# A change to a kernel

A Trainium2 kernel in raw Bass. Each change is traced through the code before it is run; then its result is given, and at the end why.

## The inputs

The reference program's inputs, by name, type and shape:

~~~text
x: float32 [4, 256, 256]
ctx_2048: float32 [4, 256, 256]
mask_BxSxS2_ff0: float32 [4, 256, 256]
L0_attn_Wqkv: float32 [256, 2560]
L0_attn_Wo: float32 [2048, 256]
L0_xattn_wq: float32 [256, 256]
L0_xattn_bq: float32 [256]
L0_xattn_wk: float32 [256, 256]
L0_xattn_bk: float32 [256]
L0_xattn_wv: float32 [256, 256]
L0_xattn_bv: float32 [256]
L0_xattn_wo: float32 [256, 256]
L0_xattn_bo: float32 [256]
L0_ffn_Wr: float32 [16, 256]
L0_ffn_br: float32 [16]
L0_ffn_W1: float32 [1024, 256]
L0_ffn_W2: float32 [256, 1024]
~~~

## The kernel

This version passes the check below. Parts that the changes do not touch are left out, as marked.

~~~python
from contextlib import ExitStack
import numpy as np
import concourse.bass as bass
from concourse import mybir
F32 = mybir.dt.float32
F32R = mybir.dt.float32r
BF16 = mybir.dt.bfloat16
ACT = mybir.ActivationFunctionType
ALU = mybir.AluOpType
AX_X = mybir.AxisListType.X
P = 128
B, T, C = 4, 256, 256
TT = T // P
CK = C // P
NH, NKV, HD = 16, 2, 128
PAIRS = NH // 2
QUADS = NH // 4
SCALE = 0.08838834764831845
SOFTCAP = 30.0
XH, XD = 16, C // 16
# ... lines 21 to 27 left out
NBANK = 7
# ... lines 29 to 32 left out
PW = (NH + 2 * NKV) * HD // PIECES
def rotate_ops(b):
    ops = [("split_x", 0)]
    for i in range(PAIRS + 1):
        if b == 0 and (i == 0 or i % 2 and i < PAIRS - 1):
            ops += [("piece", 0), ("piece", 1)] if i == 0 else [("piece", (i + 3) // 2)]
        ops.append(("rot", i))
    return [(kind, b, i, 0) for kind, i in ops]
def score_ops(b):
    ops = []
    for j in range(PAIRS):
        ops += [("near", j)] + [("far", j // 2)] * (j % 2)
    return [(kind, b, i, 0) for kind, i in ops]
def mix_ops(b):
    ops = [("val", 0)]
    for j in range(PAIRS + 2):
        if j < PAIRS:
            ops += [("mix", 2 * j), ("mix", 2 * j + 1)]
        if 0 <= j - 1 < PAIRS:
            ops.append(("turn", j - 1))
        if 0 <= j - 2 < PAIRS:
# ... lines 54 to 60 stand in the diff
    for g in range(QUADS):
        ops += [("turn_p", 2 * g), ("turn_p", 2 * g + 1)]
        if g + 1 < QUADS:
            ops.append(("xscore", g + 1))
        if g + 2 < QUADS:
            ops.append(("turn_q", g + 2))
        ops.append(("xmix", g))
    ops += [("turn_o", 0), ("quant_o", 0), ("turn_ox", 0), ("outproj", 0)]
    return [(kind, b, i, t) for kind, i in ops]
def network_ops(b, t):
    ops = [("turn_z", 0), ("route", 0), ("turn_r", 0), ("turn_m", 0), *(("hidden", i) for i in range(HPARTS)), ("ffn", 0)]
# ... lines 72 to 87 stand in the diff
    past = lambda kind, b, i, n: (kind, b, i, 0) if i >= 0 else (kind, b - 1, i + n, 0)
# ... lines 89 to 105 stand in the diff
        "query": [("turn_x", b, 0, t), ("turn_k", b, QUADS - 1, 0)],
        "turn_q": [("query", b, 0, t), ("xscore", b, i - 2, t)],
        "xscore": [("turn_q", b, i, t), ("turn_k", b, i, 0)],
        "turn_p": [("xscore", b, i // 2, t)],
        "xmix": [("turn_p", b, 2 * i, t), ("turn_p", b, 2 * i + 1, t)],
        "turn_o": [("xmix", b, QUADS - 1, t)],
        "quant_o": [("turn_o", b, 0, t)],
        "turn_ox": [("quant_o", b, 0, t)],
        "outproj": [("turn_ox", b, 0, t), ("ffn", b - 2, 0, t)],
        "turn_z": [("outproj", b, 0, t)],
        "route": [("turn_z", b, 0, t)],
        "turn_r": [("route", b, 0, t)],
        "turn_m": [("turn_r", b, 0, t)],
        "hidden": [("turn_m", b, 0, t)],
        "ffn": [("hidden", b, n, t) for n in range(HPARTS)],
    }
    return [s for s in table.get(kind, []) if s[1] >= 0 and s[2] >= 0]
def make_plan():
    every = range(B)
    streams = [("context", [op for b in every for op in context_ops(b)]),
               *(("cross", [op for b in every for op in cross_ops(b, t)]) for t in range(TT)),
               *(("network", [op for b in every for op in network_ops(b, t)]) for t in range(TT)),
               ("mix", [op for b in every for op in mix_ops(b)]),
# ... lines 129 to 137 stand in the diff
            if op[0] == "turn_p" and op[2] % 2 and engine == "A":
                engine, length = "D", 600
            if engine == "P" and op[0] in BANKS and len(released) >= NBANK:
                now = max(now, released[BANKS[op[0]] - NBANK - 1] + HOP)
            now = max(now, after[engine])
            start = now if start is None else start
            now += length
            after[engine] = now
            if engine != "P" and release is None:
                release = now
            now += HOP
        return start, now - HOP, after, release
    while any(ops for _, ops in streams):
        ready = []
        for rank, (name, ops) in enumerate(streams):
            if ops and all(s in end for s in sources(ops[0])):
# ... lines 154 to 163 stand in the diff
       "attn": NH, "attn_T": PAIRS, "projected": PAIRS, "ln1": 8, "rstd1": 1, "kv": 8, "k_T": QUADS}
PER_TILE = {"ln2": 6, "ln3": 5, "rstd2": 1, "rstd3": 1, "y1_bias": 1, "quant_y": 6, "quant_o": 6, "y_T": 1,
            "query": 4, "q_T": QUADS, "xmasked": 6 * QUADS, "xexp": 4 * QUADS, "probs_T_even": QUADS,
            "probs_T_odd": QUADS, "xout": QUADS, "xattn": 2, "o_T": 1, "z_T": 1, "logits": 1, "route": 11,
            "route_exp": 1, "mask_T": 1, "gelu": HPARTS, "masked": HPARTS, "stored": 16}
def build_decoder(nc, x, xT, ctxT, mask, wqkv, wo, wkvT, xwq, xwo, xbias, wrT, br, w1T, w2T,
                  cos, sin, ident, out):
    plan = make_plan()
    where = {}
    n_uses = 0
    for kind, b, i, t in plan:
        for k in range(BANKS.get(kind, 0)):
            where[kind, b, i, t, k] = n_uses
            n_uses += 1
    used = sorted(where, key=where.get)
    with ExitStack() as ctx:
        def sb(name, shape, dt=F32, parts=P):
            return ctx.enter_context(nc.sbuf_tensor(name, [parts, *shape], dt))
        def sem(name):
            return ctx.enter_context(nc.semaphore(name))
        banks = [ctx.enter_context(nc.psum_tensor(f"bank{i}", [P, 512], F32)) for i in range(NBANK)]
        acc = ctx.enter_context(nc.psum_tensor("acc", [P, TT, C], F32))
        stage = sb("stage", [3, CK, PW])
        wq_hi = sb("wqkv_hi", [CK, PIECES * PW], F32R)
        wq_lo = sb("wqkv_lo", [CK, PIECES * PW], F32R)
        wo_s = sb("wo_s", [NH, C])
        wkv_s = sb("wkv_s", [CK, 2 * C])
        w1_s = sb("w1_s", [CK, HID])
        w2_s = sb("w2_s", [HT, C])
        wr_s = sb("wr_s", [CK, NBLK])
        br_s = sb("br_s", [1], parts=NBLK)
        xw_T = sb("xw_T", [2, CK, C], BF16)
        xw_scale = sb("xw_scale", [2, C])
        bias_s = sb("bias_s", [4, C])
# ... lines 198 to 204 left out
        xT_s = sb("xT_s", [CK, T])
        x_hi, x_lo = sb("x_hi", [CK, T], F32R), sb("x_lo", [CK, T], F32R)
# ... lines 207 to 215 left out
        y1 = sb("y1", [2, TT, C])
        ctx_s = sb("ctx_s", [CK, T])
        mask_s = sb("mask_s", [TT, T])
        parts = sb("parts", [TT, XH, 4, XD], F32R)
        kS = sb("kS", [QUADS, 2, T], F32R)
# ... lines 221 to 225 left out
        xo_T = sb("xo_T", [TT, QUADS, P])
        xrec = sb("xrec", [2, XH])
        q_tmp = sb("q_tmp", [TT, C])
        q_int = sb("q_int", [TT, C], BF16)
        q_intT = sb("q_intT", [TT, CK, P], BF16)
        q_amax, q_scale, q_rs = sb("q_amax", [TT]), sb("q_scale", [TT]), sb("q_rs", [TT])
        z_T = sb("z_T", [TT, CK, P])
# ... lines 233 to 242 left out
        z1, y3 = (flat[:, (HT + CK * n) * T:(HT + CK * (n + 1)) * T].rearrange("p (t c) -> p t c", t=TT)
                  for n in range(2))
        z = [sb("z", [TT, C])[:], z1]
# ... lines 246 to 256 left out
        piece_hi, piece_lo = sem("piece_hi"), sem("piece_lo")
        consts_set, bias_scaled = sem("consts_set"), sem("bias_scaled")
        quant_w, scale_diag, xw_T_done, xw_scale_done = (sem("quant_w"), sem("scale_diag"),
# ... lines 260 to 265 left out
        def bank(kind, b, i=0, t=0, k=0):
            return banks[where[kind, b, i, t, k] % NBANK]
        def wait_filled(eng, kind, b, i=0, t=0, k=0):
            if b >= 0:
                eng.wait_ge(filled, where[kind, b, i, t, k] + 1)
        tiles = [(k, i) for k, _, i, _ in score_ops(0)]
        tile_at = {t: n for n, t in enumerate(tiles)}
        def released(key):
            kind, b, i, t, k = key
            table = {
                "rot": ("roped", 3 * i + 2), "val": ("values", 0),
                "near": ("capped", tile_at.get(("near", i))), "far": ("capped", tile_at.get(("far", i))),
                "mix": ("attn", i), "turn": ("attn_T", i), "ctx": ("kv", 4 * i + 1), "turn_x": ("y_T", 0),
                "query": ("query", 0), "turn_k": ("k_T", i), "turn_q": ("q_T", i),
                "xscore": ("xmasked", 6 * i + 3 * k + 1),
                "turn_p": ("probs_T_odd" if i % 2 else "probs_T_even", i // 2), "xmix": ("xout", i),
                "turn_o": ("xattn", 1), "turn_ox": ("o_T", 0), "outproj": ("ln2", 0),
# ... lines 283 to 289 stand in the diff
        block = ctx.enter_context(nc.Block())
        @block.sync
        def _(sp):
            rows = lambda a: a.rearrange("(k p) n -> p k n", p=P)
            order = [PIECES - 1, *range(PIECES - 1)]
            def load_tokens(b):
                if b == 1:
                    sp.wait_ge(quant_w, 14)
                for t in range(TT):
                    wait_for(sp, "ln2", b - 2, 1, t)
                sp.dma_start(y1[:, b % 2], rows(x[b])).then_inc(xtok_in, 16)
            def load_context(b):
                wait_filled(sp, "ctx", b - 1, 1)
                sp.dma_start(ctx_s[:], rows(ctxT[b])).then_inc(ctx_in, 16)
            def load_mask(b):
                for t in range(TT):
                    wait_for(sp, "xmasked", b - 1, 6 * QUADS - 2, t)
# ... lines 307 to 312 left out
            for n, c in enumerate(order[1:], start=1):
                if n >= 3:
                    sp.wait_ge(piece_lo, n - 2)
                sp.dma_start(stage[:, n % 3], rows(wqkv[:, c * PW:(c + 1) * PW])).then_inc(piece_in[n], 16)
            sp.dma_start(wo_s[:], rows(wo)).then_inc(wo_in, 16)
            load_tokens(0)
            for w, a in enumerate((xwq, xwo)):
                sp.dma_start((z[0], y1[:, 1])[w], rows(a)).then_inc(xw_in, 16)
            sp.dma_start(bias_s[:].rearrange("p a c -> p (a c)"), xbias.partition_broadcast(P)).then_inc(xbias_in, 16)
            sp.dma_start(wkv_s[:], rows(wkvT)).then_inc(wkv_in, 16)
            load_context(0)
            load_mask(0)
            sp.dma_start(w1_s[:], rows(w1T)).then_inc(ffn_in, 16)
            sp.dma_start(w2_s[:], rows(w2T)).then_inc(ffn_in, 16)
            sp.dma_start(wr_s[:], rows(wrT)).then_inc(route_in, 16)
            sp.dma_start(br_s[:], br).then_inc(route_in, 16)
            done = set()
# ... lines 330 to 336 stand in the diff
                elif kind == "ctx" and i == TT - 1 and b + 1 < B:
                    load_context(b + 1)
                elif kind == "xscore" and i == QUADS - 1 and both and b + 1 < B:
                    load_mask(b + 1)
                elif kind == "ffn":
                    wait_for(sp, "ln3", b, 4, t)
                    sp.dma_start(out[b, t * P:(t + 1) * P, :], y3[:, t, :]).then_inc(sig["stored", t], 16)
            for t in range(TT):
                sp.wait_ge(sig["stored", t], 16 * B)
        @block.tensor
        def _(pe):
            mm, transpose = nc.tensor.matmul, nc.tensor.transpose
            def claim(kind, b, i=0, t=0, k=0):
                n = where[kind, b, i, t, k]
                if n >= NBANK:
                    pe.wait_ge(*released(used[n - NBANK]))
                return banks[n % NBANK]
            def three_pass(ps, lhs, rhs, k, last):
                for n, (i, j) in enumerate(((0, 0), (0, 1), (1, 0))):
                    ins = mm(ps, lhs[i], rhs[j], start=(k == 0 and n == 0), stop=(last and n == 2))
                return ins
            def rot(b, i):
                ps = claim("rot", b, i)
                wait_for(pe, "x_lo", b)
                pe.wait_ge(piece_lo, 1 if i == 0 else 2 + (i - 1) // 2)
                for m in range(2):
                    c0 = (NH + m if i == 0 else 2 * i - 2 + m) * HD
                    for k in range(CK):
                        w = [a[:, k, c0:c0 + HD] for a in (wq_hi, wq_lo)]
                        ins = three_pass(ps[:, m * T:(m + 1) * T], w, [x_hi[:, k, :], x_lo[:, k, :]], k, k == CK - 1)
                ins.then_inc(filled, 1)
# ... lines 368 to 373 stand in the diff
                        xk = [a[:, k, t * P:(t + 1) * P] for a in (x_hi, x_lo)]
                        w = [a[:, k, c0:c0 + NKV * HD] for a in (wq_hi, wq_lo)]
                        ins = three_pass(ps[:, t * C:(t + 1) * C], xk, w, k, k == CK - 1)
                ins.then_inc(filled, 1)
            def near(b, j):
                ps = claim("near", b, j)
                wait_for(pe, "rotated", b, j + 1)
                mm(ps[:, :], k_T[:, j // 4, 0:P], q_T[:, j % 4].rearrange("p h q -> p (h q)"),
                   start=True, stop=True).then_inc(filled, 1)
            def far(b, i):
                ps = claim("far", b, i)
                wait_for(pe, "rotated", b, 2 * i + 2)
                s = (2 * i) % 4
# ... lines 387 to 389 left out
            def mix(b, i):
                j, t = divmod(i, 2)
                ps = claim("mix", b, i)
                wait_for(pe, "values", b)
                wait_for(pe, "causal", b, tile_at["near", j])
                if t:
                    wait_for(pe, "causal", b, tile_at["far", j // 2])
# ... lines 397 to 404 left out
            def turn(b, j):
                ps = claim("turn", b, j)
                wait_for(pe, "attn", b, 2 * j + 1)
                for m in range(2):
                    for t in range(TT):
                        ins = transpose(ps[:, m * T + t * P:m * T + (t + 1) * P], a_s[:, j % 2, t, m, :], ident_s[:])
                ins.then_inc(filled, 1)
            def proj(b, j):
                wait_for(pe, "attn_T", b, j)
                if j == 0:
                    wait_for(pe, "ln1", b - 1, 0)
                    if b == 0:
                        pe.wait_ge(wo_in, 16)
                for t in range(TT):
                    for m in range(2):
                        ins = mm(acc[:, t, :], a_T[:, j % 2, m, t * P:(t + 1) * P], wo_s[:, 2 * j + m, :],
# ... lines 421 to 435 stand in the diff
                ins.then_inc(filled, 1)
            def context(b, t):
                ps = claim("ctx", b, t)
                pe.wait_ge(ctx_in, 16 * (b + 1))
                pe.wait_ge(wkv_in, 16)
                for k in range(CK):
                    ins = mm(ps[:, :], ctx_s[:, k, t * P:(t + 1) * P], wkv_s[:, k, :], start=(k == 0), stop=(k == CK - 1))
                ins.then_inc(filled, 1)
            def turn_ints(kind, b, t, signal):
                ps = claim(kind, b, 0, t)[:].bitcast(BF16)
                wait_for(pe, signal, b, 5, t)
                for k in range(CK):
                    ins = transpose(ps[:, k * P:(k + 1) * P], q_int[:, t, k * P:(k + 1) * P], identb_s[:])
                ins.then_inc(filled, 1)
            def int_product(kind, b, t, signal, w):
                ps = claim(kind, b, 0, t)
# ... lines 452 to 454 left out
                for k in range(CK):
                    ins = mm(ps[:, 0:C], q_intT[:, t, k, :], xw_T[:, w, k, :], start=(k == 0), stop=(k == CK - 1))
# ... lines 457 to 459 left out
            def turn_k(b, g):
                ps = claim("turn_k", b, g)
# ... lines 462 to 466 left out
            def turn_q(b, g, t):
                ps = claim("turn_q", b, g, t)
# ... lines 469 to 472 left out
            def xscore(b, g, t):
                ps = [claim("xscore", b, g, t, m) for m in range(2)]
# ... lines 475 to 482 left out
            def turn_p(b, i, t):
                ps = claim("turn_p", b, i, t)
# ... lines 485 to 491 left out
            def xmix(b, g, t):
                ps = claim("xmix", b, g, t)
# ... lines 494 to 501 left out
            def turn_o(b, t):
                ps = claim("turn_o", b, 0, t)
                wait_for(pe, "xout", b, QUADS - 1, t)
                for g in range(QUADS):
                    ins = transpose(ps[:, g * P:(g + 1) * P], xo_T[:, t, g, :], ident_s[:])
                ins.then_inc(filled, 1)
            def turn_z(b, t):
                ps = claim("turn_z", b, 0, t)
                wait_for(pe, "ln2", b, 5, t)
                for k in range(CK):
                    ins = transpose(ps[:, k * P:(k + 1) * P], z[b % 2][:, t, k * P:(k + 1) * P], ident_s[:])
                ins.then_inc(filled, 1)
            def route(b, t):
                ps = claim("route", b, 0, t)
# ... lines 516 to 518 left out
                for k in range(CK):
                    ins = mm(ps[0:NBLK, 0:P], wr_s[:, k, :], z_T[:, t, k, :], start=(k == 0), stop=(k == CK - 1))
                ins.then_inc(filled, 1)
            def turn_r(b, t):
                ps = claim("turn_r", b, 0, t)
                wait_for(pe, "logits", b, 0, t)
                transpose(ps[:, 0:NBLK], lg_T[:, t * P:(t + 1) * P], ident_s[0:NBLK, 0:NBLK]).then_inc(filled, 1)
            def turn_m(b, t):
                ps = claim("turn_m", b, 0, t)[:].bitcast(BF16)
                wait_for(pe, "route", b, 10, t)
                transpose(ps[0:NBLK, 0:P], keep[:, t, :], identb_s[:]).then_inc(filled, 1)
            def hidden(b, part, t):
# ... lines 531 to 533 left out
                ps = claim("hidden", b, part, t, 0)
                for m in range(n):
                    for k in range(CK):
                        ins = mm(ps[:, m * P:(m + 1) * P], w1_s[:, k, (n * part + m) * P:(n * part + m + 1) * P],
                                 z_T[:, t, k, :], start=(k == 0), stop=(k == CK - 1))
                ins.then_inc(filled, 1)
                ps = claim("hidden", b, part, t, 1)
# ... lines 541 to 545 left out
            def ffn(b, t):
                ps = claim("ffn", b, 0, t)
                wait_for(pe, "masked", b, HPARTS - 1, t)
                for n in range(HT):
                    ins = mm(ps[:, 0:C], g_T[:, t, n, :], w2_s[:, n, :], start=(n == 0), stop=(n == HT - 1))
                ins.then_inc(filled, 1)
            pe.wait_ge(tables_in, 48)
            pe.wait_ge(consts_set, CONSTS)
            for kind, b, i, t in plan:
                if kind == "rot":
                    rot(b, i)
                elif kind == "val":
                    val(b)
                elif kind == "near":
                    near(b, i)
                elif kind == "far":
                    far(b, i)
                elif kind == "mix":
                    mix(b, i)
                elif kind == "turn":
# ... lines 566 to 573 stand in the diff
                    turn_ints(kind, b, t, "quant_y")
                elif kind == "query":
                    int_product(kind, b, t, "y_T", 0)
                elif kind == "turn_k":
                    turn_k(b, i)
                elif kind == "turn_q":
                    turn_q(b, i, t)
                elif kind == "xscore":
                    xscore(b, i, t)
                elif kind == "turn_p":
                    turn_p(b, i, t)
                elif kind == "xmix":
                    xmix(b, i, t)
# ... lines 587 to 590 left out
                elif kind == "outproj":
                    int_product(kind, b, t, "o_T", 1)
                elif kind == "turn_z":
                    turn_z(b, t)
                elif kind == "route":
                    route(b, t)
                elif kind == "turn_r":
                    turn_r(b, t)
                elif kind == "turn_m":
                    turn_m(b, t)
                elif kind == "hidden":
                    hidden(b, i, t)
                elif kind == "ffn":
                    ffn(b, t)
        @block.scalar
        def _(act):
            activation, copy = nc.scalar.activation, nc.scalar.copy
            def evacuate(dst, src, kind, b, i, t, name):
                wait_filled(act, kind, b, i, t)
                copy(dst, src).then_inc(sig[name, t], 1)
            def split_piece(n):
                act.wait_ge(piece_in[n], 16)
                c = PIECES - 1 if n == 0 else n - 1
                copy(wq_hi[:, :, c * PW:(c + 1) * PW], stage[:, n % 3]).then_inc(piece_hi, 1)
            def split_x(b):
                act.wait_ge(x_in, 16 * (b + 1))
                wait_filled(act, "rot", b - 1, PAIRS)
                copy(x_hi[:], xT_s[:]).then_inc(sig["x_hi", 0], 1)
            def val(b):
                wait_filled(act, "val", b)
                wait_filled(act, "mix", b - 1, NH - 1)
                copy(v_s[:, :, :, 0:HD], bank("val", b)[:].rearrange("p (t g d) -> p t g d", t=TT, g=NKV))\
# ... lines 623 to 626 left out
            def score(kind, b, i):
                n = tile_at[kind, i]
                if kind == "near":
                    dst = p_near[:, i % NEAR].rearrange("p h q -> p (h q)")
                    prev = (b, 2 * (i - NEAR) + 1) if i >= NEAR else (b - 1, 2 * range(i, PAIRS, NEAR)[-1] + 1)
                else:
                    dst = p_far[:, i % 2].rearrange("p h q -> p (h q)")
                    prev = (b, 4 * (i - 2) + 3) if i >= 2 else (b - 1, 4 * (i + QUADS - 2) + 3)
                wait_filled(act, "mix", *prev)
                wait_filled(act, kind, b, i)
                activation(dst, bank(kind, b, i)[:], ACT.Tanh, scale=SCALE / SOFTCAP).then_inc(sig["capped", 0], 1)
                wait_for(act, "capped", b, n)
                activation(dst, dst, ACT.Exp, scale=SOFTCAP).then_inc(sig["expd", 0], 1)
            def turn(b, j):
                if j < 2:
                    wait_for(act, "projected", b - 1, PAIRS - 2 + j)
# ... lines 643 to 651 stand in the diff
                    wait_filled(act, "xscore", b - 1, g, t, 1)
                evacuate(kS[:, g].rearrange("p a k -> p (a k)"), bank("turn_k", b, g)[:], "turn_k", b, g, 0, "k_T")
            def turn_q(b, g, t):
                wait_filled(act, "xscore", *((b, g - 2) if g >= 2 else (b - 1, g + QUADS - 2)), t, 1)
                evacuate(qS[:, t, g % 2].rearrange("p a q -> p (a q)"), bank("turn_q", b, g, t)[:, 0:2 * P],
                         "turn_q", b, g, t, "q_T")
            def xexp(b, g, t):
                for m in range(2):
                    wait_for(act, "xmasked", b, 6 * g + 3 * m + 2, t)
                    for m2 in range(2):
                        activation(xs[:, t, m, m2, :], xs[:, t, m, m2, :], ACT.Exp, bias=xneg[:, t, m, m2:m2 + 1])\
                            .then_inc(sig["xexp", t], 1)
            def turn_p(b, i, t):
                g, m = divmod(i, 2)
                if m == 0:
                    wait_filled(act, "xmix", *((b, g - 1) if g else (b - 1, QUADS - 1)), t)
                    evacuate(xp_T[:, t, 0].rearrange("p m k q -> p (m k q)"), bank("turn_p", b, i, t)[:],
                             "turn_p", b, i, t, "probs_T_even")
            def route_exp(b, t):
                wait_for(act, "route", b, 1, t)
                activation(prob[:, t, :], r_in[:, t, :], ACT.Exp).then_inc(sig["route_exp", t], 1)
            def hidden(b, part, t):
                wait_filled(act, "ffn", b - 1, 0, t)
                n = HT // HPARTS
                wait_filled(act, "hidden", b, part, t, 0)
                activation(g_T[:, t, n * part:n * (part + 1), :].rearrange("p h n -> p (h n)"),
                           bank("hidden", b, part, t, 0)[:], ACT.Gelu).then_inc(sig["gelu", t], 1)
            for kind, b, i, t in plan:
                if kind == "split_x":
                    split_x(b)
                elif kind == "piece":
                    split_piece(i)
                elif kind == "val":
                    val(b)
                elif kind in ("near", "far"):
# ... lines 687 to 694 stand in the diff
                    turn_q(b, i, t)
                elif kind == "xscore":
                    xexp(b, i, t)
                elif kind == "turn_p":
                    turn_p(b, i, t)
                elif kind == "turn_x":
                    evacuate(q_intT[:, t].rearrange("p k q -> p (k q)"), bank(kind, b, 0, t)[:].bitcast(BF16)[:, 0:CK * P],
                             kind, b, 0, t, "y_T")
                elif kind == "turn_ox":
                    evacuate(q_intT[:, t].rearrange("p k q -> p (k q)"), bank(kind, b, 0, t)[:].bitcast(BF16)[:, 0:CK * P],
                             kind, b, 0, t, "o_T")
                elif kind == "xmix":
                    wait_filled(act, "turn_o", b - 1, 0, t)
                    evacuate(xo_T[:, t, i, :], bank(kind, b, i, t)[:, 0:P], kind, b, i, t, "xout")
                elif kind == "turn_z":
                    wait_filled(act, "hidden", b - 1, HPARTS - 1, t, 0)
                    evacuate(z_T[:, t].rearrange("p k q -> p (k q)"), bank(kind, b, 0, t)[:, 0:CK * P], kind, b, 0, t, "z_T")
                elif kind == "route":
                    wait_filled(act, "turn_r", b - 1, 0, t)
                    wait_filled(act, kind, b, 0, t)
                    activation(lg_T[:, t * P:(t + 1) * P], bank(kind, b, 0, t)[0:NBLK, 0:P], ACT.Identity, bias=br_s[:])\
                        .then_inc(sig["logits", t], 1)
                elif kind == "turn_r":
                    route_exp(b, t)
                elif kind == "turn_m":
                    wait_filled(act, "hidden", b - 1, HPARTS - 1, t, 1)
                    evacuate(keep_T[:, t * P:(t + 1) * P], bank(kind, b, 0, t)[0:NBLK, :].bitcast(BF16)[:, 0:P],
                             kind, b, 0, t, "mask_T")
                elif kind == "hidden":
                    hidden(b, i, t)
        @block.vector
        def _(dve):
# ... lines 727 to 735 left out
            def split_piece(n):
# ... lines 737 to 739 left out
                v.tensor_tensor(wq_lo[:, :, cols], stage[:, n % 3], wq_hi[:, :, cols].bitcast(F32), ALU.subtract)\
                    .then_inc(piece_lo, 1)
            def split_x(b):
                wait_for(dve, "x_hi", b)
                v.tensor_tensor(x_lo[:], xT_s[:], x_hi[:].bitcast(F32), ALU.subtract).then_inc(sig["x_lo", 0], 1)
            def rope(b, i):
                ps = bank("rot", b, i)[:].rearrange("p (h q) -> p h q", h=2)
# ... lines 747 to 749 left out
                if i == 0:
                    wait_filled(dve, "far", b - 1, QUADS - 1)
                    dst = k_T[:]
                else:
                    j = i - 1
                    wait_filled(dve, "far", *((b, (j - 4) // 2) if j >= 4 else (b - 1, (j + PAIRS - 4) // 2)))
                    dst = q_T[:, j % 4]
                wait_filled(dve, "rot", b, i)
                c, s = (a[:].unsqueeze(1).to_broadcast([P, 2, T]) for a in (cos_s, sin_s))
                v.tensor_tensor(dst, ps, c, ALU.mult).then_inc(sig["roped", 0], 1)
                lower, upper = slice(0, HD // 2), slice(HD // 2, HD)
                t = rope_t[:, n % 2]
                v.tensor_tensor(t[lower], ps[upper], s[upper], ALU.mult).then_inc(sig["roped", 0], 1)
                v.tensor_tensor(t[upper], ps[lower], s[lower], ALU.mult).then_inc(sig["roped", 0], 1)
            def mix(b, i):
                j, t = divmod(i, 2)
                wait_filled(dve, "mix", b, i)
# ... lines 767 to 770 left out
                ps = bank("mix", b, i)[:, 0:2 * (HD + 1)].rearrange("p (h d) -> p h d", h=2)
# ... lines 772 to 774 left out
                v.tensor_tensor(a_s[:, j % 2, t], ps[:, :, 0:HD], rec.to_broadcast([P, 2, HD]), ALU.mult)\
                    .then_inc(sig["attn", 0], 1)
            def layer_norm(n, b, do, done, h, y, tiles, t=0):
# ... lines 778 to 787 left out
                for a in tiles:
                    do(v.tensor_scalar(y[:, a, :], h[:, a, :], moments[n][:, a, 0:1], rstd[n][:, a:a + 1],
                                       ALU.subtract, ALU.mult))
            def norm1(b):
# ... lines 792 to 795 left out
                do(v.tensor_tensor(h, acc[:], h, ALU.add))
                layer_norm(0, b, do, done, h, h, range(TT))
            def quantise(src, do, done, tiles):
                c = slice(tiles[0], tiles[-1] + 1)
                do(v.tensor_reduce(q_amax[:, c], src[:, c], AX_X, ALU.max, apply_absolute_value=True))
                done()
                do(v.tensor_scalar(q_scale[:, c], q_amax[:, c], 1.0 / QMAX, EPS_Q, ALU.mult, ALU.max))
                done()
                do(v.reciprocal(q_rs[:, c], q_scale[:, c]))
                done()
                for a in tiles:
                    do(v.tensor_scalar(q_tmp[:, a, :], src[:, a, :], q_rs[:, a:a + 1], QMAX, ALU.mult, ALU.min))
                done()
# ... lines 809 to 828 stand in the diff
                    v.tensor_scalar(bias_s[:, 0, :], bias_s[:, 0, :], factor, None, ALU.mult).then_inc(bias_scaled, 1)
            def context(b, t):
                do, done = steps(sig["kv", 0], b * PER["kv"] + 4 * t)
                wait_filled(dve, "ctx", b, t)
                wait_for(dve, "ln2", b - 1, 5, t)
                wait_filled(dve, "turn_q", b - 1, QUADS - 1, t)
                if t == 0:
                    for a in range(TT):
# ... lines 837 to 843 stand in the diff
                                   bias_s[:, 2, :].rearrange("p (h c) -> p h c", h=XH), ALU.add))
                done()
                k = q_tmp[:, t, :].rearrange("p (h c) -> p h c", h=XH).unsqueeze(2).to_broadcast([P, XH, 2, XD])
                do(v.tensor_copy(parts[:, t, :, 0:4:2, :], k))
                done()
                do(v.tensor_tensor(parts[:, t, :, 1:4:2, :], k, parts[:, t, :, 0:4:2, :].bitcast(F32), ALU.subtract))
# ... lines 850 to 856 stand in the diff
                quantise(y1[:, b % 2], do, done, [t])
            def dequantise(ps, w, t, do):
                do(v.scalar_tensor_tensor(q_tmp[:, t, :], ps[:, 0:C], q_scale[:, t:t + 1], xw_scale[:, w, :],
                                          ALU.mult, ALU.mult))
            def query(b, t):
                wait_filled(dve, "query", b, 0, t)
                if b == 0:
                    dve.wait_ge(xw_scale_done, 2)
                    dve.wait_ge(bias_scaled, 1)
                do, done = steps(sig["query", t], b * PER_TILE["query"])
                dequantise(bank("query", b, 0, t), 0, t, do)
                done()
                do(v.tensor_tensor(q_tmp[:, t, :], q_tmp[:, t, :], bias_s[:, 0, :], ALU.add))
                done()
                wait_filled(dve, "turn_k", b, QUADS - 1)
# ... lines 872 to 875 left out
            def xscore(b, g, t):
# ... lines 877 to 879 left out
                for m in range(2):
                    wait_filled(dve, "turn_p", *((b, 2 * (g - 1) + m) if g else (b - 1, 2 * (QUADS - 1) + m)), t)
                    wait_filled(dve, "xscore", b, g, t, m)
                    for m2 in range(2):
                        do(v.tensor_tensor_reduce(out=xs[:, t, m, m2, :], in0=bank("xscore", b, g, t, m)[:, m2 * T:(m2 + 1) * T],
# ... lines 885 to 887 left out
                    do(v.tensor_scalar(xneg[:, t, m, :], xmax[:, t, m, :], -1.0, None, ALU.mult))
            def turn_p(b, i, t):
                g, m = divmod(i, 2)
                if m:
                    wait_filled(dve, "xmix", *((b, g - 1) if g else (b - 1, QUADS - 1)), t)
                    wait_filled(dve, "turn_p", b, i, t)
                    v.tensor_copy(xp_T[:, t, 1].rearrange("p m k q -> p (m k q)"), bank("turn_p", b, i, t)[:])\
                        .then_inc(sig["probs_T_odd", t], 1)
            def turn_o(b, t):
                wait_filled(dve, "turn_o", b, 0, t)
                wait_for(dve, "query", b, 3, t)
                ps = bank("turn_o", b, 0, t)[:].rearrange("p (h w) -> p h w", w=XW)
# ... lines 900 to 902 left out
                v.tensor_tensor(q_tmp[:, t, :].rearrange("p (h c) -> p h c", h=XH), ps[:, :, 0:XD],
                                rec.to_broadcast([P, XH, XD]), ALU.mult).then_inc(sig["xattn", t], 1)
# ... lines 905 to 908 left out
            def outproj(b, t):
                wait_filled(dve, "outproj", b, 0, t)
                do, done = steps(sig["ln2", t], b * PER_TILE["ln2"])
                dequantise(bank("outproj", b, 0, t), 1, t, do)
# ... lines 913 to 915 left out
                wait_filled(dve, "turn_z", b - 2, 0, t)
                wait_for(dve, "ln3", b - 2, 0, t)
                layer_norm(1, b, do, done, q_tmp, z[b % 2], [t], t)
            def router(b, t):
                do, done = steps(sig["route", t], b * PER_TILE["route"])
                wait_filled(dve, "turn_r", b, 0, t)
                ps = bank("turn_r", b, 0, t)[:, 0:NBLK]
# ... lines 923 to 930 left out
                do(v.tensor_scalar(prob[:, t, :], prob[:, t, :], r_rec[:, t:t + 1], None, ALU.mult))
# ... lines 932 to 939 left out
                do(v.tensor_tensor(equal[:, t], equal[:, t], before_s[:], ALU.mult))
# ... lines 941 to 945 left out
                wait_filled(dve, "turn_m", b - 1, 0, t)
                do(v.tensor_scalar(keep[:, t, :], rank[:, t, :], TOPK - 0.5, None, ALU.is_lt))
            def hidden(b, part, t):
# ... lines 949 to 951 left out
                wait_filled(dve, "hidden", b, part, t, 1)
                v.tensor_tensor(g, g, bank("hidden", b, part, t, 1)[:], ALU.mult).then_inc(sig["masked", t], 1)
            def ffn(b, t):
                wait_filled(dve, "ffn", b, 0, t)
                do, done = steps(sig["ln3", t], b * PER_TILE["ln3"])
                if b:
                    dve.wait_ge(sig["stored", t], 16 * b)
                do(v.tensor_tensor(y3[:, t, :], bank("ffn", b, 0, t)[:, 0:C], z[b % 2][:, t, :], ALU.add))
                layer_norm(2, b, do, done, y3, y3, [t], t)
            dve.wait_ge(tables_in, 48)
            for kind, b, i, t in plan:
                if kind == "split_x":
                    split_x(b)
                elif kind == "piece":
                    split_piece(i)
                elif kind == "rot":
                    rope(b, i)
                elif kind == "mix":
# ... lines 970 to 977 stand in the diff
                    quant_x(b, t)
                elif kind == "query":
                    query(b, t)
                elif kind == "xscore":
                    xscore(b, i, t)
                elif kind == "turn_p":
                    turn_p(b, i, t)
                elif kind == "turn_o":
                    turn_o(b, t)
                elif kind == "quant_o":
                    quant_o(b, t)
                elif kind == "outproj":
                    outproj(b, t)
                elif kind == "turn_r":
                    router(b, t)
                elif kind == "hidden":
                    hidden(b, i, t)
                elif kind == "ffn":
                    ffn(b, t)
        @block.gpsimd
        def _(pool):
# ... lines 999 to 1035 left out
            for kind, b, i, t in plan:
                if kind == "rot":
                    rotate(b, i)
                elif kind in ("near", "far"):
                    causal(kind, b, i)
                elif kind == "norm1":
                    inverse_root(0, b, "ln1", 5, 0, slice(0, TT))
                elif kind == "quant_x":
                    add_bias(b, t)
                elif kind == "outproj":
                    inverse_root(1, b, "ln2", 4, t, slice(t, t + 1))
                elif kind == "ffn":
# ... lines 1048 to 1053 left out
def kernel(**inputs):
# ... lines 1055 to 1080 left out
    out = nc.dram_tensor("out_y", (B, T, C), F32, kind="ExternalOutput").ap()
# ... lines 1082 to 1084 left out
~~~

## The check

Each version is built for the chip and then run in the instruction-level simulator with its race detector on. The run must end, and the outputs must be finite and agree with the reference within bounds. A version can fail by a data race, a semaphore race, a deadlock, NaN or inf, wrong values, a read of memory that it has not written, or a refusal by the build. The simulator fills memory that was never written with NaN and refuses most reads of bytes that still belong to an earlier tile. The race detector takes semaphore waits and drains, with what follows from them, as order. Queue order serves between TensorE's matmuls and transposes, except in the row-tile case below; on another engine it does not order a compute instruction's write after an earlier compute instruction's read, whatever the distance. It also counts as data races, when nothing orders them, two engines on one PSUM bank and 32-partition quadrant, reads included; two matmuls from different row tiles of one tiling mode into one bank and quadrant; and two Pool instructions in which different Q7 cores both read or both write the same 16 partitions, the cores being counted from each operand's start partition. A wait on an engine's compute instruction covers its earlier compute instructions. Most reads of SBUF or PSUM bytes last written under another tensor's name are refused, padding included.

## Change 1, to the kernel above

~~~diff
--- before.py
+++ after.py
@@ -54,7 +54,7 @@
             ops.append(("proj", j - 2))
     return [(kind, b, i, 0) for kind, i in ops + [("norm1", 0)]]
 def context_ops(b):
-    prep = [("prep", 0, 0, 0), ("prep", 0, 1, 0)] if b == 0 else []
+    prep = [(kind, 0, i, 0) for i in range(2) for kind in ("quant_w", "turn_w")] if b == 0 else []
     return [*prep, *(("ctx", b, t, 0) for t in range(TT)), *(("turn_k", b, g, 0) for g in range(QUADS))]
 def cross_ops(b, t):
     ops = [("quant_x", 0), ("turn_x", 0), ("query", 0), ("turn_q", 0), ("xscore", 0), ("turn_q", 1)]
@@ -72,16 +72,18 @@
     return [(kind, b, i, t) for kind, i in ops]
 BANKS = {"rot": 1, "val": 1, "near": 1, "far": 1, "mix": 1, "turn": 1, "ctx": 1, "turn_x": 1, "query": 1,
          "turn_k": 1, "turn_q": 1, "xscore": 2, "turn_p": 1, "xmix": 1, "turn_o": 1, "turn_ox": 1,
-         "outproj": 1, "turn_z": 1, "route": 1, "turn_r": 1, "turn_m": 1, "hidden": 2, "ffn": 1, "prep": 2}
+         "outproj": 1, "turn_z": 1, "route": 1, "turn_r": 1, "turn_m": 1, "hidden": 2, "ffn": 1, "turn_w": 2}
 STAGES = {
-    "split_x": "A500 D600", "piece": "A900 D1100", "prep": "D3000 P500 A400", "rot": "P1310 D1860 G1250", "val": "P1310 A500",
+    "split_x": "A500 D600", "piece": "A900 D1100", "quant_w": "D2900", "turn_w": "P650 D350", "rot": "P1310 D1860 G1250", "val": "P1310 A500",
     "near": "P870 A1130 G400", "far": "P870 A1130 G600", "mix": "P650 D550", "turn": "P430 A480",
-    "proj": "P1750", "norm1": "D3200", "ctx": "P1730 D3100", "turn_k": "P430 A480", "quant_x": "D1700 G700",
+    "proj": "P1750", "norm1": "D3200", "ctx": "P1730 D1900", "turn_k": "P430 A480", "quant_x": "D1700 G700",
     "turn_x": "P110 A260", "query": "P220 D2050", "turn_q": "P220 A270", "xscore": "P430 D1800 A850",
     "turn_p": "P430 A480", "xmix": "P530 A170", "turn_o": "P430 D650", "quant_o": "D1700", "turn_ox": "P110 A260",
     "outproj": "P220 D2900", "turn_z": "P220 A270", "route": "P440 A260", "turn_r": "P60 D3500",
     "turn_m": "P60 A130", "hidden": "P2000 A480 D600", "ffn": "P3500 D2400"}
 HOP = 200
+ARRIVAL = {"split_x": lambda i: 3500, "piece": lambda i: 5000 + 2900 * i, "quant_w": lambda i: 30000, "ctx": lambda i: 35000,
+           "proj": lambda i: 28000, "hidden": lambda i: 50000}
 CREDIT = {"context": [0] * 4, "cross": [0] * 4, "network": [0] * 4, "rotate": [0] * 4, "score": [0] * 4, "mix": [0] * 4}
 def sources(op):
     kind, b, i, t = op
@@ -89,17 +91,18 @@
     both = lambda kind, b: [(kind, b, 0, n) for n in range(TT)]
     table = {
         "split_x": [("rot", b - 1, PAIRS, 0), ("val", b - 1, 0, 0)],
-        "prep": [("mix", 0, 3, 0)],
-        "rot": [("split_x", b, 0, 0), past("far", b, (i - 5) // 2 if i else -1, QUADS)],
+        "quant_w": [("turn_w", 0, i - 1, 0)],
+        "turn_w": [("quant_w", 0, i, 0)],
+        "rot": [("split_x", b, 0, 0), ("piece", 0, 1 + (i - 1) // 2 if i else 0, 0), past("far", b, (i - 5) // 2 if i else -1, QUADS)],
         "near": [("rot", b, i + 1, 0), past("mix", b, 2 * (i - NEAR) + 1, NH) if i >= NEAR else
                  ("mix", b - 1, 2 * range(i, PAIRS, NEAR)[-1] + 1, 0)],
         "far": [("rot", b, 2 * i + 2, 0), past("mix", b, 4 * (i - 2) + 3, NH)],
-        "val": [("split_x", b, 0, 0), ("mix", b - 1, NH - 1, 0)] + [("piece", 0, 0, 0)] * (b == 0),
+        "val": [("split_x", b, 0, 0), ("mix", b - 1, NH - 1, 0)] + [("piece", 0, 0, 0)],
         "mix": [("near", b, i // 2, 0)] + [("far", b, i // 4, 0)] * (i % 2) + [past("turn", b, i // 2 - 2, PAIRS)],
         "turn": [("mix", b, 2 * i + 1, 0), past("proj", b, i - 2, PAIRS)],
         "proj": [("turn", b, i, 0)] + [("norm1", b - 1, 0, 0)] * (i == 0),
         "norm1": [("proj", b, PAIRS - 1, 0), *both("outproj", b - 2)],
-        "ctx": both("outproj", b - 1) if b else [("prep", 0, 1, 0)],
+        "ctx": both("outproj", b - 1) if b else [("turn_w", 0, 1, 0)],
         "turn_k": [("ctx", b, 1, 0)],
         "quant_x": [("norm1", b, 0, 0), ("ctx", b, 1, 0)],
         "turn_x": [("quant_x", b, 0, t)],
@@ -129,9 +132,9 @@
                ("score", [op for b in every for op in score_ops(b)]),
                ("rotate", [op for b in every for op in rotate_ops(b)])]
     free = dict.fromkeys("PADG", 0)
-    end, released, plan = {}, [], []
+    begin, end, released, plan = {}, {}, [], []
     def run(op):
-        now = max([end[s] + HOP for s in sources(op)], default=0)
+        now = max([end[s] + HOP for s in sources(op)] + [ARRIVAL[op[0]](op[2]) if op[0] in ARRIVAL and op[1] == 0 else 0])
         after, start, release = dict(free), None, None
         for stage in STAGES[op[0]].split():
             engine, length = stage[0], int(stage[1:])
@@ -154,10 +157,11 @@
                 ready.append((run(ops[0])[0] - CREDIT[name][ops[0][1]], rank))
         _, rank = min(ready)
         op = streams[rank][1].pop(0)
-        _, end[op], free, release = run(op)
+        begin[op], end[op], free, release = run(op)
         released += [release] * BANKS.get(op[0], 0)
         plan.append(op)
     make_plan.length = max(free.values())
+    make_plan.begin = begin
     return plan
 PER = {"x_hi": 1, "x_lo": 1, "roped": 3 * (PAIRS + 1), "rotated": PAIRS + 1, "values": 1,
        "capped": PAIRS + QUADS, "expd": PAIRS + QUADS, "causal": PAIRS + QUADS, "attn_rec": NH,
@@ -283,7 +287,7 @@
                 "turn_z": ("z_T", 0), "route": ("logits", 0), "turn_r": ("route", 1), "turn_m": ("mask_T", 0),
                 "hidden": ("gelu" if k == 0 else "masked", i), "ffn": ("ln3", 0),
             }
-            if kind == "prep":
+            if kind == "turn_w":
                 return (xw_T_done if k == 0 else xw_scale_done), i + 1
             name, n = table[kind]
             return sig[name, t], count(name, b, n)
@@ -330,7 +334,7 @@
             for kind, b, i, t in plan:
                 done.add((kind, b, i, t))
                 both = all((kind, b, i, n) in done for n in range(TT))
-                if kind == "prep" and i == 1:
+                if kind == "quant_w" and i == 1:
                     load_tokens(1)
                 elif kind == "outproj" and both and b + 2 < B:
                     load_tokens(b + 2)
@@ -368,6 +372,7 @@
             def val(b):
                 ps = claim("val", b)
                 wait_for(pe, "x_lo", b)
+                pe.wait_ge(piece_lo, 1)
                 c0 = (NH + NKV) * HD
                 for t in range(TT):
                     for k in range(CK):
@@ -421,15 +426,15 @@
                                  start=(j == 0 and t == 0 and m == 0), stop=(j == PAIRS - 1 and m == 1),
                                  skip_group_check=True)
                 ins.then_inc(sig["projected", 0], 1)
-            def prep(i):
-                ps = claim("prep", 0, i, 0, 0)[:].bitcast(BF16)
+            def turn_w(i):
+                ps = claim("turn_w", 0, i, 0, 0)[:].bitcast(BF16)
                 pe.wait_ge(quant_w, 7 * (i + 1))
                 for k in range(CK):
                     for o in range(CK):
                         ins = transpose(ps[:, k * C + o * P:k * C + (o + 1) * P], q_int[:, o, k * P:(k + 1) * P],
                                         identb_s[:])
                 ins.then_inc(filled, 1)
-                ps = claim("prep", 0, i, 0, 1)
+                ps = claim("turn_w", 0, i, 0, 1)
                 pe.wait_ge(scale_diag, CK * (i + 1))
                 for o in range(CK):
                     ins = mm(ps[:, o * P:(o + 1) * P], ones[:], q_tmp[:, o, 0:P], start=True, stop=True)
@@ -566,8 +571,8 @@
                     turn(b, i)
                 elif kind == "proj":
                     proj(b, i)
-                elif kind == "prep":
-                    prep(i)
+                elif kind == "turn_w":
+                    turn_w(i)
                 elif kind == "ctx":
                     context(b, i)
                 elif kind == "turn_x":
@@ -643,9 +648,9 @@
                 else:
                     wait_for(act, "projected", b, j - 2)
                 evacuate(a_T[:, j % 2].rearrange("p h q -> p (h q)"), bank("turn", b, j)[:], "turn", b, j, 0, "attn_T")
-            def prep(i):
-                wait_filled(act, "prep", 0, i, 0, 0)
-                copy(xw_T[:, i].rearrange("p k c -> p (k c)"), bank("prep", 0, i, 0, 0)[:].bitcast(BF16)[:, 0:CK * C])\
+            def turn_w(i):
+                wait_filled(act, "turn_w", 0, i, 0, 0)
+                copy(xw_T[:, i].rearrange("p k c -> p (k c)"), bank("turn_w", 0, i, 0, 0)[:].bitcast(BF16)[:, 0:CK * C])\
                     .then_inc(xw_T_done, 1)
             def turn_k(b, g):
                 for t in range(TT):
@@ -687,8 +692,8 @@
                     score(kind, b, i)
                 elif kind == "turn":
                     turn(b, i)
-                elif kind == "prep":
-                    prep(i)
+                elif kind == "turn_w":
+                    turn_w(i)
                 elif kind == "turn_k":
                     turn_k(b, i)
                 elif kind == "turn_q":
@@ -809,20 +814,21 @@
                 do(v.tensor_scalar(q_tmp[:, c], q_tmp[:, c], -QMAX, ROUND, ALU.max, ALU.add))
                 done()
                 do(v.tensor_scalar(q_int[:, c], q_tmp[:, c], ROUND, None, ALU.subtract))
-            def prep(i):
+            def quant_weight(i):
                 src = (z[0], y1[:, 1])[i]
                 dve.wait_ge(xw_in, 32)
                 do, done = steps(quant_w, 7 * i)
                 if i:
-                    wait_filled(dve, "prep", 0, 0, 0, 1)
+                    wait_filled(dve, "turn_w", 0, 0, 0, 1)
                 quantise(src, do, done, range(TT))
                 done()
                 for o in range(CK):
                     v.tensor_scalar(q_tmp[:, o, 0:P], ident_s[:], q_scale[:, o:o + 1], None, ALU.mult)\
                         .then_inc(scale_diag, 1)
+            def turn_w(i):
                 factor = XD ** -0.5 if i == 0 else 1.0
-                wait_filled(dve, "prep", 0, i, 0, 1)
-                v.tensor_scalar(xw_scale[:, i, :], bank("prep", 0, i, 0, 1)[:, 0:C], factor, None, ALU.mult)\
+                wait_filled(dve, "turn_w", 0, i, 0, 1)
+                v.tensor_scalar(xw_scale[:, i, :], bank("turn_w", 0, i, 0, 1)[:, 0:C], factor, None, ALU.mult)\
                     .then_inc(xw_scale_done, 1)
                 if i == 0:
                     dve.wait_ge(xbias_in, 16)
@@ -837,7 +843,7 @@
                         wait_filled(dve, "xmix", b - 1, QUADS - 1, a)
                     if b == 0:
                         dve.wait_ge(xbias_in, 16)
-                        wait_filled(dve, "prep", 0, 1, 0, 1)
+                        wait_filled(dve, "turn_w", 0, 1, 0, 1)
                 ps = bank("ctx", b, t)
                 do(v.tensor_tensor(q_tmp[:, t, :], ps[:, 0:C], bias_s[:, 1, :], ALU.add))
                 do(v.tensor_tensor(xv_s[:, t, :, 0:XD], ps[:, C:2 * C].rearrange("p (h c) -> p h c", h=XH),
@@ -850,7 +856,7 @@
             def quant_x(b, t):
                 wait_filled(dve, "turn_ox", b - 1, 0, t)
                 if b == 0:
-                    wait_filled(dve, "prep", 0, 1, 0, 0)
+                    wait_filled(dve, "turn_w", 0, 1, 0, 0)
                 do, done = steps(sig["quant_y", t], b * PER_TILE["quant_y"])
                 wait_for(dve, "ln1", b, 7)
                 wait_for(dve, "kv", b, 7)
@@ -970,8 +976,10 @@
                     mix(b, i)
                 elif kind == "norm1":
                     norm1(b)
-                elif kind == "prep":
-                    prep(i)
+                elif kind == "quant_w":
+                    quant_weight(i)
+                elif kind == "turn_w":
+                    turn_w(i)
                 elif kind == "ctx":
                     context(b, i)
                 elif kind == "quant_x":
~~~

### Trace

1. Hunks in order.
- `context_ops`: two `prep` ops become quant_w 0, turn_w 0, quant_w 1, turn_w 1.
- `BANKS`, `STAGES`, `ARRIVAL`: turn_w takes two banks, quant_w none; lengths change and earliest start times are added for b=0.
- `sources`: quant_w no longer needs mix(0,3); rot and val gain piece sources; ctx(0) needs turn_w 1.
- `make_plan`: begin times are recorded.
- `released`: renamed to turn_w, same semaphores.
- sync: `load_tokens(1)` is hung on quant_w 1.
- PE: val gains `pe.wait_ge(piece_lo, 1)`; `prep` becomes `turn_w`.
- ACT: rename only.
- DVE: `prep` is cut into `quant_weight` (z[0], y1[:,1], q_tmp, q_int, q_scale) and `turn_w` (xw_scale, bias_s).

2. Are all new keys well formed? `past` is untouched. `1 + (i - 1) // 2 if i else 0` gives rot0→0, rot1→1, rot2→1, rot3→2, rot5→3, rot7→4, rot8→4. `rotate_ops(0)` emits pieces 0 and 1 before rot0, 2 before rot1, 3 before rot3 and 4 before rot5. Each source comes earlier in its own stream. PE waits `2 + (i - 1) // 2` on `piece_lo`, so rot8 needs 5, which is pieces 0 to 4. The two agree. For quant_w 0 the source (turn_w, 0, -1, 0) is filtered by `s[2] >= 0`. The ARRIVAL expression is one list element with a conditional, and its lambdas take op[2]. The planner completes.

3. Can quant_w be planned too early? DVE waits `dve.wait_ge(xw_in, 32)`. Sync issues the two xw loads after the piece loop, whose n=3 and n=4 trips wait `piece_lo` 1 and 2. So DVE must run pieces 0 and 1 before quant_w 0, and no source says so. The planner decides by start time. The first ready ops are split_x at 3500 and quant_w at 30000. Then piece 0 starts at 5000, ending at 5000+900+200+1100 = 7200, so val can start at 7400. Piece 1 starts at 7900. All CREDIT values are 0, so `min(ready)` takes 5000, 7400 and 7900 before 30000. Pieces 0 and 1 precede quant_w 0 in every engine's list, and the cycle does not form.

4. val ahead of piece 1: ACT val waits for PE val, which needs `x_lo` and `piece_lo` 1. Piece 0 and split_x supply both, and both are earlier in the plan. Stage loads 0 to 2 have no wait on a later piece. Nothing closes a loop.

5. val ahead of rot 0: who writes its weights? Columns start at (16+2)·128 = 2304 and run 256 wide, inside piece 0, which is c=4, columns 2048 to 2559. `piece_lo` 1 follows the DVE subtract that reads wq_hi. Its wait on `piece_hi` falls in lines 737 to 739, left out; as printed, the same semaphore value serves rot 0, which reads the same piece.

6. If val(b-1) is planned after rot(b-1,8), does split_x(b) overwrite x_hi under it? ACT split_x waits only for rot 8 by name. Yet sources put val(b-1) earlier, and ACT `val` waits `wait_filled(act, "val", b)` ahead of it on the same engine. That wait persists in what ACT has observed, so the write is ordered. DVE's x_lo write follows x_hi.

7. quant_w and turn_w by values. quantise has seven `do`s: reduce, scale, reciprocal, two multiplies, clamp, subtract. Trip i=0 gives quant_w 7 and scale_diag 2. PE turn_w(0) waits 7, makes four bf16 transposes and increments `filled`, then waits scale_diag 2, does the ones products and increments again. DVE turn_w(0) waits for the k=1 fill and reads that bank. Trip i=1: DVE waits `wait_filled(dve, "turn_w", 0, 0, 0, 1)` before rewriting q_tmp, q_int and q_scale. That fill follows both PE readings and, through scale_diag, the DVE reads of q_scale. The values then reach 14 and 4. The Trainium skill warns that VectorE program order does not make a dependent access safe; here the semaphore chain supplies the order.

8. What can now run on DVE between quant_weight(i) and turn_w(i)? Rope, mix, norm1, split_x or pieces; ctx, quant_x and query all come after turn_w 1. The printed rope, mix and norm1 code touches rope_t, q_T, k_T, a_s, acc and norm buffers, not q_tmp, q_int or q_scale. The middle of `layer_norm` is left out, so its scratch cannot be checked. Later overwrites of q_tmp wait for turn_w 1 k=1 in `context`, and of q_int for k=0 in `quant_x`.

9. Bank release: could a wait point forward? `claim` waits for use n-7. For turn_w k=0 it is xw_T_done i+1, posted by ACT; for k=1 it is xw_scale_done i+1, posted by DVE. `where` iterates the same plan as PE, and an op spans at most two uses, so n-7 always belongs to an earlier op. ACT alone reads bank k=0 and DVE alone reads k=1. PE rewrites either only after its reader's increment. No collision on a bank.

10. Sync: `load_tokens(1)` waits quant_w 14, by which time DVE has finished reading y1[:,1]. The producer sits at the same plan position and needs nothing sync has yet to issue. Does xtok_in face two loads in flight? Load 1 is gated by quant_w rather than by xtok_in, so norm1(0)'s wait deserves a look; its lines 792 to 795 are left out. The old gating was also `quant_w, 14`, after a prep needing only mix 3, while norm1 needs all of proj. The hunk adds no new kind of overlap, though the semaphore use cannot be closed entirely.

11. g_T and later stages: hidden follows norm1(0), hence every proj, mix, near and rot, and now every piece by source. Reuse of staging z[0] by ln2 follows turn_w 1 through ctx and quant_x. Does a use of the name `prep` survive? Every printed lookup in `where`, `released`, `context`, `quant_x` and the dispatchers is renamed; only the local list in `context_ops` keeps the word. DVE's turn_w at i=0 still waits xbias_in before scaling bias_s, and `query` waits bias_scaled 1.

12. Weighing: the riskiest change is dropping mix(0,3), which leaves only start times to keep quant_w behind pieces 0 and 1. The 30000 arrival against 5000 and 7900 closes it. The riskiest access is the second write of q_tmp and q_int, closed by `wait_filled(dve, "turn_w", 0, 0, 0, 1)`. What remains is in unprinted lines, chiefly xtok_in and the layer_norm scratch. The forecast is a pass.

Verdict before the run: it passes the check (chance of passing: 88 in 100).

### Result

The version passed the check.

## Why change 1 passed

A near version failed with a data race:

~~~text
RaceCondition: Single-core race (core 0)
READ(wqkv_hi) without proper synchronization with prior op WRITE(wqkv_hi) which is Activation instruction #2, but this READ is only synchronized with Activation instructions through #1.
Prior Instruction I-3620 : ACT TensorCopy wait:S[piece_in0]>=16 out=[dt.float32r@wqkv_hi_set+2048:[[5120, 128], [2560, 2], [1, 512]]] in=[dt.float32@stage_set:[[3072, 128], [1, 1024]]]  update:S[piece_hi]++1
[cut]
~~~

From that version to this one:

~~~diff
--- before.py
+++ after.py
@@ -373,4 +373,5 @@
                 ps = claim("val", b)
                 wait_for(pe, "x_lo", b)
+                pe.wait_ge(piece_lo, 1)
                 c0 = (NH + NKV) * HD
                 for t in range(TT):
~~~

PE `val` reads columns from `(NH + NKV) * HD` = 2304, 256 wide, of `wq_hi` and `wq_lo`. ACT writes them in piece 0, and DVE's subtract then fills `wq_lo`.

Worked through by hand, the old plan starts rot 0 at 1500 and val at 4120. So `rot` likely waited `piece_lo` 1 on PE first, and that protected val. `ARRIVAL` moves this: when the planner chooses, val can start at 7400, piece 1 only at 7900, and rot 0 follows piece 1 in its stream. Val is now planned first, and the source `("piece", 0, 0, 0)` orders only the plan, not the engines.

The near version lacks `pe.wait_ge(piece_lo, 1)` in `val`. Its message names ACT instruction #2, the copy waiting on `piece_in0` that writes `wqkv_hi` 512 wide from 2048, while the read is synchronised only through #1. That fits `wait_for(pe, "x_lo", b)`, which reaches the `x_hi` copy and no further. The message does not print the reader; it is likely val's matmul.

The added wait covers DVE's `wq_lo` write, and the ACT write through DVE's wait on it, likely in left-out lines. The rule, that a read needs synchronisation with the prior write, comes from the message.

The trace in hindsight. The forecast was right. Step 5, helped by the 7400 against 7900 in step 3, decided it: val ahead of rot 0 reads 2304 onward inside columns 2048 to 2559, and `piece_lo` 1 covers both halves. Step 3 has one wrong number: 7900 is the start that piece 1 offers before val is taken, but val's ACT stage then holds ACT until 7400+1310+200+500 = 9410, so piece 1 is planned at 9410. That is still before 30000, and the order it concludes stands. Step 12 ranked the dropped mix(0,3) and the second write of q_tmp as riskiest, and passed over the added wait in `val`, which the near run shows to be needed. Steps 5, 8 and 10 rested on left-out lines: DVE's wait on `piece_hi`, the scratch of `layer_norm`, and the `xtok_in` wait. The pass settles these for the checker only; a chip run is not run.

To carry over. When planner sources or start times change, check each engine operation that may now come first for its own semaphore wait on every operand, since an earlier neighbour's wait may have been what protected it.
